# A change to a kernel

A Trainium2 kernel in raw Bass. Each change is traced through the code before it is run; then its result is given, and at the end why.

## The inputs

The reference program's inputs, by name, type and shape:

~~~text
x: float32 [16, 128, 256]
ctx_2048: float32 [16, 128, 256]
itok_BxS_0_1023: int32 [16, 128]
L0_attn_W_qkv: float32 [768, 256]
L0_attn_W_o: float32 [256, 256]
L0_xattn_W_kvc: float32 [256, 64]
L0_xattn_W_dq: float32 [256, 96]
L0_xattn_W_uq: float32 [96, 2048]
L0_xattn_W_qr: float32 [96, 1024]
L0_xattn_W_uk: float32 [64, 2048]
L0_xattn_W_kr: float32 [64, 64]
L0_xattn_W_uv: float32 [64, 2048]
L0_xattn_W_o: float32 [2048, 256]
L0_ffn_gate_w: float32 [16, 256]
L0_ffn_w_gate: float32 [16, 256, 176]
L0_ffn_w_up: float32 [16, 256, 176]
L0_ffn_w_down: float32 [16, 176, 256]
L0_ffn_sw_gate: float32 [256, 352]
L0_ffn_sw_up: float32 [256, 352]
L0_ffn_sw_down: float32 [352, 256]
~~~

## The kernel

This version passes the check below. Parts that the changes do not touch are left out, as marked.

~~~python
from contextlib import ExitStack
import numpy as np
import concourse.bass as bass
from concourse import mybir
ALU = mybir.AluOpType
ACT = mybir.ActivationFunctionType
AX = mybir.AxisListType
F32 = mybir.dt.float32
BF16 = mybir.dt.bfloat16
I32 = mybir.dt.int32
U32 = mybir.dt.uint32
P = 128
TILES, CM = 16, 256
CC = CM // P
H, HD = 16, 16
VW = 32
KVC, QC, R = 64, 96, 64
# ... lines 18 to 23 left out
ROWW = CM + E + 1
NTOK = TILES * P
# ... lines 26 to 31 left out
def layer(nc, io, y_out):
    ctx = ExitStack()
    with ctx:
        def sb(name, shape, dt=F32):
            return ctx.enter_context(nc.sbuf_tensor(name, shape, dt))
        def sem(name):
            return ctx.enter_context(nc.semaphore(name))
        slots_dram = nc.dram_tensor("slots_dram", (E * CAP, ROWW), F32, kind="Internal").ap()
        y_dram = [nc.dram_tensor(f"y{n}_dram", (NTOK + P, CM), F32, kind="Internal").ap() for n in range(2)]
# ... lines 41 to 49 left out
        earlier = sb("earlier", [P, P], BF16)
        ones_bf = sb("ones_bf", [P, P], BF16)
        wqkv = sb("wqkv", [P, CC, 3 * CM])
# ... lines 53 to 62 left out
        xT = sb("xT", [P, CC, P])
# ... lines 64 to 73 left out
        qT = sb("qT", [P, 4, P])
        kT = sb("kT", [P, 4, P])
# ... lines 76 to 90 left out
        kk_o = sb("kk_o", [P, P])
        kr_cos = sb("kr_cos", [P, P])
        kr_sin = sb("kr_sin", [P, P])
        qcT = sb("qcT", [QC, P])
        v_b = sb("v_b", [P, KVC])
# ... lines 96 to 113 left out
        row = sb("row", [P, ROWW])
# ... lines 115 to 139 left out
        y_sb = sb("y_sb", [P, CM])
        ew = sb("ew", [P, D_RING, CC, 2 * EI])
# ... lines 142 to 144 left out
        exT = sb("exT", [P, 2, CC, P])
# ... lines 146 to 150 left out
        uqT = score_b[:, 0:12, :].rearrange("p a b -> p (a b)").rearrange("p (h q) -> p h q", q=QC)
        ukT = prob_b[:, 0:8, :].rearrange("p a b -> p (a b)").rearrange("p (h q) -> p h q", q=KVC)
        uvT = prob_b[:, 8:16, :].rearrange("p a b -> p (a b)").rearrange("p (h q) -> p h q", q=KVC)
# ... lines 154 to 165 left out
        bank = [ctx.enter_context(nc.psum_tensor(f"bank{i}", [P, 512], F32)) for i in range(8)]
        SA, SB, SC = bank[0:4], bank[4:7], bank[7]
# ... lines 168 to 180 left out
        (chain_a_rope, chain_a_att, chain_a_norm, chain_b_latent, chain_b_mask, chain_b_max, chain_b_att,
         chain_b_norm, chain_c_top, chain_c_choose, chain_c_slot, chain_c_mid, chain_d_mid, chain_e_norm) = (
            sem(f"chain_{n}") for n in ("a_rope", "a_att", "a_norm", "b_latent", "b_mask", "b_max", "b_att",
# ... lines 184 to 189 stand in the diff
        a_rs = sem("a_rs")
        a_qk = sem("a_qk")
        a_tr = sem("a_tr")
        a_qT = sem("a_qT")
        a_kT = sem("a_kT")
        a_score = sem("a_score")
# ... lines 196 to 207 left out
        a_x1 = sem("a_x1")
        b_keep = sem("b_keep")
        b_in_psum = sem("b_in_psum")
# ... lines 211 to 216 stand in the diff
        b_nope = sem("b_nope")
        b_mask = sem("b_mask")
        b_score_psum = sem("b_score_psum")
# ... lines 220 to 224 left out
        b_av = sem("b_av")
        b_attT = sem("b_attT")
        b_wo = sem("b_wo")
        b_res = sem("b_res")
# ... lines 229 to 248 left out
        c_y = sem("c_y")
        y_out_s = sem("y_out_s")
# ... lines 251 to 259 left out
        def at(eng, s, value):
            if not isinstance(value, int) or value > 0:
                eng.wait_ge(s, value)
# ... lines 263 to 299 left out
        def _(eng):
            chunked = "(c p) n -> p c n"
            def load_xT(t):
                eng.dma_start(xT[:, :, :], io["xT"][bass.ds(t, 1), :, :].rearrange(
# ... lines 304 to 307 left out
            load(wqkv, "wqkvT", wqkv_in)
# ... lines 309 to 329 left out
            for y in y_dram:
                eng.dma_start(y[NTOK:NTOK + P, :], empty_row[:, 0:CM]).then_inc(zeros_out, 16)
            def load_expert(i, k):
                e = D_RING * i + k
                at(eng, d_gu_psum, e - D_RING + 1 if not isinstance(i, int) or i else 0)
                eng.dma_start(ew[:, k, :, :], io["ew"][bass.ds(e, 1), :, :].rearrange(
                    "e (c p) n -> p (e c) n", p=P)).then_inc(ew_in[k], 16)
                at(eng, d_down, e - D_RING + 1 if not isinstance(i, int) or i else 0)
                eng.dma_start(ewd[:, k, :, :], io["ewd"][bass.ds(e, 1), :, :].rearrange(
                    "e (c p) n -> p (e c) n", c=2)).then_inc(ew_in[k], 16)
            def load_slots(i, k):
                e = D_RING * i + k
                at(eng, d_out, e - D_RING + 1 if not isinstance(i, int) or i else 0)
# ... lines 343 to 348 stand in the diff
                    load_xT(a)
                if b is not None:
                    at(eng, b_in_psum, b)
                    eng.dma_start(ctxT[:, :, :], io["ctxT"][bass.ds(b, 1), :, :].rearrange(
                        "b (c p) s -> p (b c) s", p=P)).then_inc(ctxT_in, 16)
                    at(eng, b_mask, 2 * b)
                    eng.dma_start(seg[:, :], io["seg"][bass.ds(b, 1), :].rearrange("b s -> s b"))\
                       .then_inc(seg_in, 16)
                if a is not None:
# ... lines 358 to 368 stand in the diff
            with eng.Fori(1, E // D_RING) as i:
                for k in range(D_RING):
                    load_expert(i, k)
# ... lines 372 to 376 left out
            for g in range(4):
                for n in range(2):
                    yv = y_dram[n][0:NTOK, :].rearrange(tokens, p=P, j=4)
# ... lines 380 to 385 left out
        def _(eng):
            def turn(out, in_):
                return eng.transpose(out, in_, ident[0:in_.shape[0], 0:in_.shape[0]])
            def a_project(t):
# ... lines 390 to 396 stand in the diff
                mm.then_inc(a_qkv, 1)
            def a_turn(t):
                if isinstance(t, int) and t == 0:
                    eng.wait_ge(const_in, 16 * 10)
                eng.wait_ge(a_qk, t + 1)
                at(eng, a_attT, t)
                for s in range(2):
                    for g in range(4):
# ... lines 405 to 419 stand in the diff
                for g in range(4):
                    for j in range(4):
                        mm = eng.matmul(SA[0][VW * j:VW * j + VW, P * g:P * g + P], v_a[:, 4 * g + j, :],
                                        prob_a[:, 4 * j + g, :], start=True, stop=True)
                mm.then_inc(a_av, 1)
            def a_turn_raw(t):
                eng.wait_ge(a_raw, t + 1)
                for g in range(4):
                    mm = turn(SA[2][:, P * g:P * g + P], att_raw[:, g, :])
                mm.then_inc(a_raw_turned, 1)
            def a_turn_out(t):
                eng.wait_ge(a_att, t + 1)
                for c in range(CC):
                    mm = turn(SA[3][:, P * c:P * c + P], att_a[:, P * c:P * c + P])
                mm.then_inc(a_attT_psum, 1)
            def a_out(t):
                if isinstance(t, int) and t == 0:
                    eng.wait_ge(wlate_in, 16 * 9)
                eng.wait_ge(a_attT, t + 1)
                for c in range(CC):
                    mm = eng.matmul(SA[1][:, 0:CM], att_aT[:, c, :], wo[:, c, :], start=c == 0, stop=c == CC - 1)
                mm.then_inc(a_wo, 1)
            def b_input(t):
                if isinstance(t, int) and t == 0:
                    eng.wait_ge(wlate_in, 16 * 9)
                    eng.wait_ge(wqk_sb, 2)
                    eng.wait_ge(wvo_sb, 4)
                eng.wait_ge(a_x1, t + 1)
                eng.wait_ge(ctxT_in, 16 * (t + 1))
                at(eng, b_pT, 4 * t)
                for c in range(CC):
                    turn(SB[2][:, P * c:P * c + P], x1[:, P * c:P * c + P])
                for c in range(CC):
                    mm = eng.matmul(SB[2][:, CM:CM + P], wkvc2[:, c, :], ctxT[:, c, :],
                                    start=c == 0, stop=c == CC - 1)
# ... lines 455 to 461 stand in the diff
                    eng.matmul(SB[0][:, P * (1 + s):P * (2 + s)], wkr2[:, s, :], kk_e[0:KVC, :],
                               start=True, stop=True)
                turn(SB[0][:, 3 * P:3 * P + KVC], kk_e[0:KVC, :]).then_inc(b_qc_psum, 1)
            def b_queries(t, half):
                eng.wait_ge(b_qc, t + 1)
                for use, bk in enumerate((SB[1], SB[2], SB[0])):
                    if half == 1:
# ... lines 469 to 474 stand in the diff
                        mm = eng.matmul(bk[:, P * j:P * j + P], w, qcT[:, :], start=True, stop=True)
                    mm.then_inc(b_q_psum, 1)
            def b_scores(t, g):
# ... lines 478 to 482 left out
                elif g == 3:
                    eng.wait_ge(b_score, 4 * t + 1)
                for j in range(4):
                    h = 4 * g + j
                    qq, kk = (qq_e, kk_e) if h % 2 == 0 else (qq_o, kk_o)
                    mm = eng.matmul(SB[(1 + g) % 3][:, P * j:P * j + P], qq[:, h // 2, :], kk[:, :],
                                    start=True, stop=True)
                mm.then_inc(b_score_psum, 1)
            def b_turn(t, g):
                eng.wait_ge(b_weights, 4 * t + g + 1)
                eng.wait_ge(b_score, 4 * t + min(g + 2, 4))
                if g == 3:
                    eng.wait_ge(b_pT, 4 * t + 1)
                for j in range(4):
                    mm = turn(SB[(2 + g) % 3][:, P * j:P * j + P], prob_b[:, 4 * g + j, :])
                mm.then_inc(b_pT_psum, 1)
            def b_values(t, half):
                eng.wait_ge(b_pT, 4 * t + 2 + 2 * half)
                for odd in range(2):
                    heads = prob_bT[:, 8 * half + odd:8 * half + 8:2, :]
# ... lines 503 to 514 stand in the diff
                for c in range(CC):
                    mm = turn(SC[:, P * c:P * c + P], x2[:, P * c:P * c + P])
                mm.then_inc(c_xT_psum, 1)
            def c_router(t):
                eng.wait_ge(c_xT, t + 1)
                for c in range(CC):
                    mm = eng.matmul(SC[:, 0:E], x2T[:, c, :], wgate[:, c, :], start=c == 0, stop=c == CC - 1)
                mm.then_inc(c_logit_psum, 1)
            def c_up(t, half):
                if half == 0:
                    eng.wait_ge(c_logit, t + 1)
                else:
                    eng.wait_ge(c_mid, 2 * t + 1)
                for c in range(CC):
                    mm = eng.matmul(SC[:, 0:2 * SH], x2T[:, c, :], wsh[:, c, 2 * SH * half:2 * SH * (half + 1)],
                                    start=c == 0, stop=c == CC - 1)
                mm.then_inc(c_gu_psum, 1)
# ... lines 532 to 548 left out
            def multiply_wqk():
                eng.wait_ge(wqk_in, 16 * 2)
                for h in range(H):
                    mm = eng.matmul(bank[4 + h // 8][0:QC, KVC * (h % 8):KVC * (h % 8) + KVC], uqT[:, h, :],
# ... lines 553 to 555 left out
            def multiply_wvo():
                eng.wait_ge(wvo_in, 16 * 4)
                for h in range(H):
# ... lines 559 to 562 left out
                    mm = eng.matmul(bank[(6, 7, 4, 5)[j // 2]][KVC * odd:KVC * odd + KVC, CM * (j % 2):CM * (j % 2) + CM],
                                    uvT[:, h, :], wox, start=True, stop=True)
                    if h % 4 == 3:
                        mm.then_inc(wvo_psum, 1)
# ... lines 567 to 627 stand in the diff
                if have(i, k, 0):
                    e = D_RING * i + k
                    eng.wait_ge(ex_in[k], 16 * (i + 1))
                    at(eng, d_xT, two_ago(e, i, 0))
                    for c in range(CC):
                        mm = turn(bank[k % 2][:, P * c:P * c + P], ex[:, k, P * c:P * c + P])
                    mm.then_inc(d_xT_psum, 1)
                if have(i, k, 1):
# ... lines 636 to 639 left out
                    for c in range(CC):
                        mm = eng.matmul(bank[2 + s % 2][:, 0:2 * EI], exT[:, s % 2, c, :], ew[:, s, c, :],
                                        start=c == 0, stop=c == CC - 1)
# ... lines 643 to 659 left out
            eng.wait_ge(c_y, TILES)
            run_experts(expert, eng)
        @block.scalar
        def _(eng):
            def a_value_copy(t):
                eng.wait_ge(a_qkv, t + 1)
                at(eng, a_av, t)
                eng.activation(v_a[:, :, 0:HD], SA[1][:, 0:CM].rearrange("p (h d) -> p h d", d=HD),
# ... lines 668 to 679 stand in the diff
                eng.wait_ge(a_av, t + 1)
                at(eng, a_raw_turned, t)
# ... lines 682 to 688 stand in the diff
                                   ACT.Exp, scale=SCALE_A).then_inc(a_exp, 1)
            def a_att_copy(t):
                eng.wait_ge(a_attT_psum, t + 1)
                at(eng, a_wo, t)
                eng.activation(att_aT[:, :, :], SA[3][:, 0:CM].rearrange("p (c q) -> p c q", q=P),
                               ACT.Copy).then_inc(a_attT, 1)
            def b_input_copy(t):
                eng.wait_ge(b_in_psum, t + 1)
                at(eng, b_qc_psum, t)
                at(eng, b_score_psum, 4 * t)
# ... lines 699 to 704 stand in the diff
                src = SB[0][:, :].rearrange("p (j q) -> p j q", q=P)
                eng.activation(qq_e[0:KVC, 4 * half:4 * half + 4, :], src[0:KVC], ACT.Copy)
                eng.activation(qq_o[KVC:2 * KVC, 4 * half:4 * half + 4, :], src[KVC:2 * KVC],
                               ACT.Copy).then_inc(b_nope, 1)
            def b_exps(t, g):
                eng.wait_ge(b_score, 4 * t + g + 1)
                at(eng, b_pT_psum, 4 * t)
                for j in range(4):
                    h = 4 * g + j
                    ins = eng.activation(prob_b[:, h, :], score_b[:, h, :], ACT.Exp, bias=negmax_b[:, h:h + 1],
                                         accum_out=den_b[:, h:h + 1])
                ins.then_inc(b_prob, 1)
            def b_prob_copy(t, g):
                eng.wait_ge(b_pT_psum, 4 * t + g + 1)
                at(eng, b_av, 2 * t)
                eng.activation(prob_bT[:, 4 * g:4 * g + 4, :], SB[(2 + g) % 3][:, :].rearrange(
                    "p (j q) -> p j q", q=P), ACT.Copy).then_inc(b_pT, 1)
            def b_att_copy(t, half):
                eng.wait_ge(b_av, 2 * t + half + 1)
                at(eng, b_wo, t)
                eng.activation(att_bT[:, 4 * half:4 * half + 4, :], SB[half][:, :].rearrange(
                    "p (j q) -> p j q", q=P), ACT.Copy).then_inc(b_attT, 1)
            def c_input_copy(t):
                eng.wait_ge(b_x2, t + 1)
                at(eng, c_sent, 16 * TOPK * t)
                at(eng, y_out_s, 32 * t)
                eng.activation(row[:, 0:CM], x2[:, :], ACT.Copy).then_inc(c_row, 1)
                eng.wait_ge(c_xT_psum, t + 1)
                at(eng, c_gu_psum, 2 * t)
                eng.activation(x2T[:, :, :], SC[:, 0:CM].rearrange("p (c q) -> p c q", q=P),
                               ACT.Copy).then_inc(c_xT, 1)
# ... lines 736 to 740 left out
            def c_gate_exp(t, half):
                eng.wait_ge(c_gu_psum, 2 * t + half + 1)
                at(eng, c_mid, 2 * t)
                eng.activation(sh_exp[:, half, :], SC[:, 0:SH], ACT.Tanh, scale=0.5).then_inc(c_gexp2, 1)
            def c_mid_copy(t):
                eng.wait_ge(c_midT_psum, t + 1)
                at(eng, c_down, t)
                eng.activation(sh_midT[:, 0:2, :], SC[:, 0:2 * P].rearrange("p (c q) -> p c q", q=P), ACT.Copy)
                eng.activation(sh_midT[0:SI - 2 * P, 2, :], SC[0:SI - 2 * P, 2 * P:3 * P],
                               ACT.Copy).then_inc(c_midT, 1)
            def copy_wqk():
                for b in range(2):
                    eng.wait_ge(wqk_psum, b + 1)
                    eng.activation(wqk[:, 512 * b:512 * b + 512], bank[4 + b][0:QC, :], ACT.Copy).then_inc(wqk_sb, 1)
            def copy_wvo():
                for n, b in enumerate((6, 7, 4, 5)):
                    eng.wait_ge(wvo_psum, n + 1)
                    eng.activation(wvo[:, 2 * n:2 * n + 2, :], bank[b][:, :].rearrange("p (j o) -> p j o", o=CM),
                                   ACT.Copy).then_inc(wvo_sb, 1)
            for dst, name in ((cos_a, "cos_a"), (sin_a, "sin_a"), (ident, "ident"), (cos_b, "cos_b"),
                              (sin_b, "sin_b"), (key_pos, "key_pos"), (slot_base, "slot_base"),
                              (expert_no, "expert_no"), (earlier, "earlier")):
                eng.dma_start(dst[:, :], io[name]).then_inc(const_in, 16)
# ... lines 764 to 813 stand in the diff
                    e = D_RING * i + k
                    eng.wait_ge(d_xT_psum, e + 1)
                    at(eng, d_gu_psum, two_ago(e, i, 0))
                    eng.activation(exT[:, k % 2, :, :], bank[k % 2][:, 0:CM].rearrange("p (c q) -> p c q", q=P),
                                   ACT.Copy).then_inc(d_xT, 1)
# ... lines 819 to 824 left out
                if have(i, k, 2):
# ... lines 826 to 828 left out
                    eng.activation(e_midT[:, s % 2, :, :], bank[4 + s % 2][0:EI // 2, 0:2 * P].rearrange(
                        "p (c q) -> p c q", q=P), ACT.Copy).then_inc(d_midT, 1)
            run_experts(expert, eng)
# ... lines 832 to 838 stand in the diff
                src = SA[0][:, :].rearrange(pairs, two=2)
                dst = qk_sin[:, :].rearrange(pairs, two=2)
# ... lines 841 to 843 left out
                then(eng.tensor_tensor(qk_rot[:, :], qk_cos[:, :], qk_sin[:, :], ALU.add))
                then(eng.tensor_tensor(qk_sq[:, :], qk_rot[:, :], qk_rot[:, :], ALU.mult))
                at(eng, a_rs, t)
                eng.tensor_reduce(qk_ss[:, :], qk_sq[:, :].rearrange("p (i d) -> p i d", d=HD), AX.X, ALU.add)\
                   .then_inc(a_ss, 1)
            def a_scale(t):
                eng.wait_ge(a_rs, t + 1)
                at(eng, a_tr, 2 * t)
                eng.tensor_tensor(qk_pad[:, :, 0:HD], qk_rot[:, :].rearrange("p (i d) -> p i d", d=HD),
                                  qk_rs[:, :, None].to_broadcast([P, 2 * H, HD]), ALU.mult).then_inc(a_qk, 1)
            def a_normalise(t):
                eng.wait_ge(a_raw_turned, t + 1)
                then = link(eng, chain_a_att, t)
                heads = SA[2][:, :].rearrange("p (h d) -> p h d", d=VW)
                then(eng.reciprocal(rec_a[:, :, None], heads[:, :, HD:HD + 1]))
                at(eng, a_attT_psum, t)
                eng.tensor_tensor(att_a[:, :].rearrange("p (h d) -> p h d", d=HD), heads[:, :, 0:HD],
                                  rec_a[:, :, None].to_broadcast([P, H, HD]), ALU.mult).then_inc(a_att, 1)
# ... lines 862 to 868 left out
            def a_residual(t):
                eng.wait_ge(a_wo, t + 1)
                eng.wait_ge(x_in_s, 16 * (t + 1))
                eng.tensor_tensor(res_a[:, :], SA[1][:, 0:CM], x_in[:, :], ALU.add).then_inc(a_res, 1)
                eng.wait_ge(a_res, t + 1)
# ... lines 874 to 891 stand in the diff
                    eng.wait_ge(b_q_psum, 6 * t + 3 * half + use + 1)
# ... lines 893 to 898 stand in the diff
                    eng.tensor_tensor(dst[rows, 4 * half:4 * half + 4, :].rearrange("p j q -> p (j q)"),
                                      qr_cos[rows, half, :], qr_sin[rows, half, :], ALU.add).then_inc(b_rope, 1)
            def b_window(t):
                eng.wait_ge(seg_in, 16 * (t + 1))
                at(eng, b_score, 4 * t)
                then = link(eng, chain_b_mask, 3 * t)
                then(eng.tensor_copy(seg_f[:, :], seg[:, :]))
                then(eng.tensor_scalar(mask_d[:, :], key_pos[:, :], seg_f[:, :], None, ALU.subtract))
                then(eng.tensor_scalar(mask_b[:, :], mask_d[:, :], 0.0, NEG, ALU.is_gt, ALU.mult))
                eng.tensor_scalar(mask_d[:, :], mask_d[:, :], -float(LOOKBACK), NEG, ALU.is_lt, ALU.mult)\
                   .then_inc(b_mask, 1)
                eng.wait_ge(b_mask, 2 * t + 1)
                eng.tensor_tensor(mask_b[:, :], mask_b[:, :], mask_d[:, :], ALU.add).then_inc(b_mask, 1)
                eng.wait_ge(b_mask, 2 * t + 2)
            def b_maxima(t, g):
                eng.wait_ge(b_score_psum, 4 * t + g + 1)
                at(eng, b_prob, 4 * t)
                then = link(eng, chain_b_max, 4 * t + g)
                alone(eng)
                for j in range(4):
                    h = 4 * g + j
                    ins = eng.tensor_tensor_reduce(score_b[:, h, :], SB[(1 + g) % 3][:, P * j:P * j + P],
                                                   mask_b[:, :], SCALE_B, -3.0e38, ALU.add, ALU.max,
                                                   max_b[:, h:h + 1])
                then(ins)
                eng.tensor_scalar(negmax_b[:, 4 * g:4 * g + 4], max_b[:, 4 * g:4 * g + 4], -1.0, None,
                                  ALU.mult).then_inc(b_score, 1)
            def b_weigh(t, g):
                eng.wait_ge(b_prob, 4 * t + g + 1)
                heads = slice(4 * g, 4 * g + 4)
# ... lines 929 to 931 left out
            def b_residual(t):
                eng.wait_ge(b_wo, t + 1)
                eng.wait_ge(b_keep, t + 1)
                eng.tensor_tensor(res_b[:, :], SB[0][:, 0:CM], x1_keep[:, :], ALU.add).then_inc(b_res, 1)
                eng.wait_ge(b_res, t + 1)
                at(eng, c_row, t)
                at(eng, c_xT_psum, t)
                norm("b", res_b, x2, link(eng, chain_b_norm, t), b_var, b_rstd, t, b_x2)
# ... lines 940 to 945 left out
            def c_choose(t):
# ... lines 947 to 956 left out
                for k in range(1, TOPK):
                    then(eng.scalar_tensor_tensor(chosen[:, k % 2, :], expert_no[:, :], top_nof[:, k:k + 1],
                                                  chosen[:, (k - 1) % 2, :], ALU.is_equal, ALU.add))
# ... lines 960 to 963 left out
                then(eng.tensor_reduce(wsum[:, 0:1], wsel[:, :], AX.X, ALU.add))
                then(eng.tensor_scalar(wsum[:, 1:2], wsum[:, 0:1], 1e-20, None, ALU.add))
                then(eng.reciprocal(wrec[:, :], wsum[:, 1:2]))
                at(eng, c_sent, 16 * TOPK * t)
                then(eng.tensor_scalar(row[:, CM:CM + E], wsel[:, :], wrec[:, :], None, ALU.mult))
                eng.tensor_scalar(row[:, ROWW - 1:ROWW].bitcast(I32), row[:, ROWW - 1:ROWW].bitcast(I32),
                                  float(P), None, ALU.add).then_inc(c_row, 1)
            def c_slots(t):
# ... lines 972 to 976 left out
                eng.tensor_tensor(seen_bf[:, :], seen_bf[:, :], chosen_bf[:, :], ALU.add)
# ... lines 978 to 981 left out
                eng.tensor_scalar(slot_no[:, :], slot8[:, :], -1.0, float(NOSLOT), ALU.mult, ALU.add)\
                   .then_inc(c_slot, 1)
            def c_middle(t, half):
                eng.wait_ge(c_gexp2, 2 * t + half + 1)
                then = link(eng, chain_c_mid, 2 * t + half)
                then(eng.scalar_tensor_tensor(sh_act[:, half, :], sh_exp[:, half, :], 1.0, SC[:, 0:SH],
                                              ALU.add, ALU.mult))
                at(eng, c_midT_psum, t)
                eng.scalar_tensor_tensor(sh_mid[:, SH * half:SH * half + SH], sh_act[:, half, :], 0.5,
                                         SC[:, SH:2 * SH], ALU.mult, ALU.mult).then_inc(c_mid, 1)
            def c_result(t):
                eng.wait_ge(c_down, t + 1)
                at(eng, y_out_s, 32 * t)
                eng.tensor_copy(y_sb[:, :], SC[:, 0:CM]).then_inc(c_y, 1)
# ... lines 996 to 998 left out
            eng.memset(v_a[:, :, HD:HD + 1], 1.0)
            eng.memset(ones_bf[:, :], 1.0).then_inc(dve_setup, 1)
            eng.wait_ge(dve_setup, 4)
            eng.wait_ge(const_in, 16 * 10)
            def step(a, b, c):
# ... lines 1004 to 1045 stand in the diff
                    e, s = D_RING * i + k - 1, (k - 1) % D_RING
                    b = bank[2 + s % 2]
                    eng.wait_ge(d_exp, e + 1)
                    then = link(eng, chain_d_mid, e)
                    then(eng.scalar_tensor_tensor(e_act[:, s % 2, :], e_exp[:, s % 2, :], 1.0, b[:, 0:EI],
                                                  ALU.add, ALU.mult))
# ... lines 1052 to 1054 left out
                if have(i, k, 3):
# ... lines 1056 to 1059 left out
                    eng.tensor_scalar(e_out[:, s % 2, :], bank[6 + s % 2][:, 0:CM], ex[:, s, bass.ds(e + CM, 1)],
                                      None, ALU.mult).then_inc(d_out, 1)
            run_experts(expert, eng)
            for g in range(4):
# ... lines 1064 to 1066 left out
                then(eng.tensor_tensor(fin, fin, fin_in[1][g], ALU.add))
# ... lines 1068 to 1080 left out
        def _(eng):
            def root(var_ap, eps_tile, out, chain, base, done_s, eps, scale=None):
                alone(eng)
                if scale is None:
                    ins = eng.tensor_scalar(eps_tile, var_ap, eps, None, ALU.add)
                else:
                    ins = eng.tensor_scalar(eps_tile, var_ap, scale, eps, ALU.mult, ALU.add)
# ... lines 1088 to 1090 left out
            def b_copy(t):
                eng.wait_ge(a_x1, t + 1)
                at(eng, b_res, t)
                alone(eng)
                eng.tensor_copy(x1_keep[:, :], x1[:, :]).then_inc(b_keep, 1)
            def a_root(t):
                eng.wait_ge(a_ss, t + 1)
                at(eng, a_qk, t)
                root(qk_ss[:, :], qk_ms[:, :], qk_rs[:, :], chain_a_rs, t, a_rs, RMS_EPS, 1.0 / HD)
# ... lines 1100 to 1114 left out
            def c_send(t):
                eng.wait_ge(c_slot, t + 1)
                eng.wait_ge(c_row, 2 * t + 2)
                if isinstance(t, int) and t == 0:
                    eng.wait_ge(zeros_out, 16 * (E + 2))
                alone(eng)
                for k in range(TOPK):
                    eng.indirect_dma_start(
                        out=slots_dram[:, :], out_offset=bass.IndirectOffsetOnAxis(ap=slot_no[:, k:k + 1], axis=0),
                        in_=row[:, :], in_offset=None, bounds_check=last_slot, oob_is_err=False)\
# ... lines 1125 to 1129 left out
            eng.wait_ge(pool_zeros, 2)
            def step(a, b, c):
                if b is not None:
# ... lines 1133 to 1139 stand in the diff
                if a is not None:
                    a_norm_root(a)
                if b is not None:
                    b_norm_root(b)
            run_steps(step, eng)
            def expert(i, k):
                if have(i, k, 3):
# ... lines 1147 to 1150 left out
                    eng.indirect_dma_start(
                        out=y_dram[s % 2][:, :],
                        out_offset=bass.IndirectOffsetOnAxis(ap=etok[:, s:s + 1], axis=0),
                        in_=e_out[:, s % 2, :], in_offset=None, bounds_check=last_row, oob_is_err=True,
                        compute_op=ALU.add).then_inc(d_added[s % 2], 16)
            eng.wait_ge(y_out_s, 32 * TILES)
# ... lines 1157 to 1160 left out
def _tables():
    pos = np.arange(P, dtype=np.float32)
    inv_a = (1.0 / np.float32(10000.0) ** (np.arange(0, HD, 2, dtype=np.float32) / np.float32(HD))).astype(np.float32)
    ang_a = np.repeat(pos[:, None] * inv_a[None, :], 2, axis=1)
    sign_a = np.tile(np.array([-1, 1], np.float32), HD // 2)
    half = R // 2
    inv_b = (1.0 / np.float32(10000.0) ** (np.arange(half, dtype=np.float32) / np.float32(half))).astype(np.float32)
    ang_b = np.tile((pos[:, None] * inv_b[None, :]).T, (4, 1))
    sign_b = np.tile(np.repeat(np.array([-1, 1], np.float32), half), 2)[:, None]
    p = np.arange(P)
    return {
        "ident": np.eye(P, dtype=np.float32),
        "cos_a": np.tile(np.cos(ang_a), (1, 2 * H)).astype(np.float32),
        "sin_a": np.tile(np.sin(ang_a) * sign_a, (1, 2 * H)).astype(np.float32),
# ... lines 1175 to 1223 left out
~~~

## The check

Each version is built for the chip and then run in the instruction-level simulator with its race detector on. The run must end, and the outputs must be finite and agree with the reference within bounds. A version can fail by a data race, a semaphore race, a deadlock, NaN or inf, wrong values, a read of memory that it has not written, or a refusal by the build. The simulator fills memory that was never written with NaN and refuses most reads of bytes that still belong to an earlier tile. The race detector takes semaphore waits and drains, with what follows from them, as order. Queue order serves between TensorE's matmuls and transposes, except in the row-tile case below; on another engine it does not order a compute instruction's write after an earlier compute instruction's read, whatever the distance. It also counts as data races, when nothing orders them, two engines on one PSUM bank and 32-partition quadrant, reads included; two matmuls from different row tiles of one tiling mode into one bank and quadrant; and two Pool instructions in which different Q7 cores both read or both write the same 16 partitions, the cores being counted from each operand's start partition. A wait on an engine's compute instruction covers its earlier compute instructions. Most reads of SBUF or PSUM bytes last written under another tensor's name are refused, padding included.

## Change 1, to the kernel above

~~~diff
--- before.py
+++ after.py
@@ -184,6 +184,7 @@
                                         "b_norm", "c_top", "c_choose", "c_slot", "c_mid", "d_mid", "e_norm"))
         chain_a_rs, chain_a_rstd, chain_b_rstd, chain_e_rstd, chain_seen = (
             sem(f"chain_{n}") for n in ("a_rs", "a_rstd", "b_rstd", "e_rstd", "seen"))
+        a_qk_psum = sem("a_qk_psum")
         a_qkv = sem("a_qkv")
         a_ss = sem("a_ss")
         a_v = sem("a_v")
@@ -211,6 +212,7 @@
         b_in = sem("b_in")
         b_qc_psum = sem("b_qc_psum")
         b_qc = sem("b_qc")
+        b_keys = sem("b_keys")
         b_q_psum = sem("b_q_psum")
         b_rot = sem("b_rot")
         b_rope = sem("b_rope")
@@ -343,6 +345,10 @@
                 eng.dma_start(ex[:, k, :], slots_dram[bass.ds(e * CAP, CAP), :]).then_inc(ex_in[k], 16)
             for k in range(D_RING):
                 load_expert(0, k)
+            def store_shared(t):
+                eng.wait_ge(c_y, t + 1)
+                eng.dma_start(y_dram[0][bass.ds(t * P, P), :], row[:, 0:CM]).then_inc(y_out_s, 16)
+                eng.dma_start(y_dram[1][bass.ds(t * P, P), :], y_sb[:, :]).then_inc(y_out_s, 16)
             def step(a, b, c):
                 if a is not None and not (isinstance(a, int) and a == 0):
                     at(eng, a_qkv, a)
@@ -358,11 +364,10 @@
                     at(eng, a_res, a)
                     eng.dma_start(x_in[:, :], io["x"][bass.ds(a, 1), :, :].rearrange("b s c -> (b s) c"))\
                        .then_inc(x_in_s, 16)
-                if c is not None:
-                    eng.wait_ge(c_y, c + 1)
-                    eng.dma_start(y_dram[0][bass.ds(c * P, P), :], row[:, 0:CM]).then_inc(y_out_s, 16)
-                    eng.dma_start(y_dram[1][bass.ds(c * P, P), :], y_sb[:, :]).then_inc(y_out_s, 16)
+                if c is not None and not (isinstance(c, int) and c == 0):
+                    store_shared(c - 1)
             run_steps(step, eng)
+            store_shared(TILES - 1)
             eng.wait_ge(c_sent, 16 * TOPK * TILES)
             for k in range(D_RING):
                 load_slots(0, k)
@@ -390,7 +395,9 @@
                 eng.wait_ge(xT_in, 16 * (t + 1))
                 at(eng, a_res, t)
                 for c in range(CC):
-                    eng.matmul(SA[0][:, :], xT[:, c, :], wqkv[:, c, 0:2 * CM], start=c == 0, stop=c == CC - 1)
+                    mm = eng.matmul(SA[0][:, :], xT[:, c, :], wqkv[:, c, 0:2 * CM], start=c == 0, stop=c == CC - 1)
+                mm.then_inc(a_qk_psum, 1)
+            def a_project_v(t):
                 for c in range(CC):
                     mm = eng.matmul(SA[1][:, 0:CM], xT[:, c, :], wqkv[:, c, 2 * CM:3 * CM],
                                     start=c == 0, stop=c == CC - 1)
@@ -405,15 +412,15 @@
                         heads = qk_pad[:, H * s + 4 * g:H * s + 4 * g + 4, :].rearrange("p h d -> p (h d)")
                         mm = turn(SA[2 + s][:, P * g:P * g + P], heads)
                     mm.then_inc(a_tr, 1)
-            def a_scores(t):
-                eng.wait_ge(a_qT, t + 1)
-                eng.wait_ge(a_kT, t + 1)
-                eng.wait_ge(a_v, t + 1)
-                for g in range(4):
-                    for j in range(4):
-                        rows = slice(32 * j, 32 * j + HD)
-                        mm = eng.matmul(SA[j][:, P * g:P * g + P], kT[rows, g, :], qT[rows, g, :],
-                                        start=True, stop=True)
+            def a_scores(t, g):
+                if g == 0:
+                    eng.wait_ge(a_qT, t + 1)
+                    eng.wait_ge(a_kT, t + 1)
+                    eng.wait_ge(a_v, t + 1)
+                for j in range(4):
+                    rows = slice(32 * j, 32 * j + HD)
+                    mm = eng.matmul(SA[j][:, P * g:P * g + P], kT[rows, g, :], qT[rows, g, :],
+                                    start=True, stop=True)
                 mm.then_inc(a_score, 1)
             def a_values(t):
                 eng.wait_ge(a_masked, 4 * t + 4)
@@ -455,7 +462,7 @@
                 mm.then_inc(b_in_psum, 1)
             def b_latent(t):
                 eng.wait_ge(b_in, t + 1)
-                at(eng, b_attT, 2 * t)
+                at(eng, b_res, t)
                 for c in range(CC):
                     eng.matmul(SB[0][0:QC, 0:P], wdq[:, c, :], x1T[:, c, :], start=c == 0, stop=c == CC - 1)
                 for s in range(2):
@@ -469,6 +476,8 @@
                         eng.wait_ge(b_rot, 4 * t + 1 + use) if use < 2 else eng.wait_ge(b_nope, 2 * t + 1)
                     elif use == 0:
                         at(eng, b_attT, 2 * t)
+                    elif use == 2:
+                        eng.wait_ge(b_keys, t + 1)
                     for j in range(4):
                         pair = slice(P * (4 * half + j), P * (4 * half + j) + P)
                         w = wqk[:, pair] if use == 2 else wqr[:, use, pair]
@@ -503,12 +512,13 @@
                     mm = eng.matmul(SB[half][KVC * odd:KVC * odd + KVC, :].rearrange("p (j q) -> p j q", q=P),
                                     v_b[:, :], heads, start=True, stop=True)
                 mm.then_inc(b_av, 1)
-            def b_out(t):
-                eng.wait_ge(b_attT, 2 * t + 2)
-                for j in range(H // 2):
+            def b_out(t, half):
+                eng.wait_ge(b_attT, 2 * t + half + 1)
+                for j in range(4 * half, 4 * half + 4):
                     mm = eng.matmul(SB[0][:, 0:CM], att_bT[:, j, :], wvo[:, j, :],
                                     start=j == 0, stop=j == H // 2 - 1)
-                mm.then_inc(b_wo, 1)
+                if half == 1:
+                    mm.then_inc(b_wo, 1)
             def c_turn(t):
                 eng.wait_ge(b_x2, t + 1)
                 at(eng, c_y, t)
@@ -567,61 +577,69 @@
             def step(a, b, c):
                 if a is not None:
                     a_project(a)
+                if b is not None:
+                    b_input(b)
+                if a is not None:
+                    a_project_v(a)
                 if b is None and c is None:
                     multiply_wqk()
                 if b is not None:
-                    b_input(b)
+                    b_latent(b)
                 if c is not None:
                     c_turn(c)
                 if b is not None:
-                    b_latent(b)
+                    b_queries(b, 0)
                 if c is not None:
                     c_router(c)
                 if b is not None:
-                    b_queries(b, 0)
-                if c is not None:
-                    c_up(c, 0)
-                if b is not None:
                     b_queries(b, 1)
-                if a is not None:
-                    a_turn(a)
-                if b is not None:
                     b_scores(b, 0)
                     b_scores(b, 1)
-                if a is not None:
-                    a_scores(a)
+                if c is not None:
+                    c_up(c, 0)
+                if a is not None:
+                    a_turn(a)
+                if b is not None:
+                    b_scores(b, 2)
+                    b_scores(b, 3)
+                if a is not None:
+                    a_scores(a, 0)
+                    a_scores(a, 1)
+                if b is not None:
+                    b_turn(b, 0)
+                if a is not None:
+                    a_scores(a, 2)
+                    a_scores(a, 3)
                 if b is None and c is None:
                     multiply_wvo()
+                if b is not None:
+                    b_turn(b, 1)
                 if c is not None:
                     c_up(c, 1)
-                if b is not None:
-                    b_scores(b, 2)
-                    b_scores(b, 3)
-                    b_turn(b, 0)
-                    b_turn(b, 1)
-                if a is not None:
-                    a_values(a)
                 if b is not None:
                     b_turn(b, 2)
                     b_turn(b, 3)
+                if a is not None:
+                    a_values(a)
+                if b is not None:
+                    b_values(b, 0)
+                if a is not None:
+                    a_turn_raw(a)
+                if b is not None:
+                    b_values(b, 1)
                 if c is not None:
                     c_ranks(c)
                 if a is not None:
-                    a_turn_raw(a)
-                if b is not None:
-                    b_values(b, 0)
+                    a_turn_out(a)
+                if b is not None:
+                    b_out(b, 0)
+                if a is not None:
+                    a_out(a)
+                if b is not None:
+                    b_out(b, 1)
                 if c is not None:
                     c_turn_mid(c)
-                if a is not None:
-                    a_turn_out(a)
-                if b is not None:
-                    b_values(b, 1)
-                if c is not None:
                     c_out(c)
-                if a is not None:
-                    a_out(a)
-                if b is not None:
-                    b_out(b)
             eng.wait_ge(wqkv_in, 16)
             run_steps(step, eng)
             def expert(i, k):
@@ -668,12 +686,12 @@
                                ACT.Copy).then_inc(a_v, 1)
             def a_q_copy(t):
                 eng.wait_ge(a_tr, 2 * t + 1)
-                at(eng, a_score, t)
+                at(eng, a_score, 4 * t)
                 eng.activation(qT[:, :, :], SA[2][:, :].rearrange("p (g q) -> p g q", q=P),
                                ACT.Copy).then_inc(a_qT, 1)
             def a_k_copy(t):
                 eng.wait_ge(a_tr, 2 * t + 2)
-                at(eng, a_score, t)
+                at(eng, a_score, 4 * t)
                 eng.activation(kT[:, :, :], SA[3][:, :].rearrange("p (g q) -> p g q", q=P),
                                ACT.Copy).then_inc(a_kT, 1)
             def a_raw_copy(t):
@@ -682,7 +700,7 @@
                 eng.activation(att_raw[:, :, :], SA[0][:, :].rearrange("p (g q) -> p g q", q=P),
                                ACT.Copy).then_inc(a_raw, 1)
             def a_exps(t):
-                eng.wait_ge(a_score, t + 1)
+                eng.wait_ge(a_score, 4 * t + 4)
                 at(eng, a_av, t)
                 for j in range(4):
                     eng.activation(prob_a[:, 4 * j:4 * j + 4, :], SA[j][:, :].rearrange("p (g q) -> p g q", q=P),
@@ -699,6 +717,12 @@
                 eng.activation(x1T[:, :, :], SB[2][:, 0:CM].rearrange("p (c q) -> p c q", q=P), ACT.Copy)
                 eng.activation(kk_e[0:KVC, :], SB[2][0:KVC, CM:CM + P], ACT.Copy)
                 eng.activation(kk_o[KVC:2 * KVC, :], SB[2][KVC:2 * KVC, CM:CM + P], ACT.Copy).then_inc(b_in, 1)
+            def b_latent_copy(t):
+                eng.wait_ge(b_qc_psum, t + 1)
+                at(eng, b_q_psum, 6 * t)
+                at(eng, b_av, 2 * t)
+                eng.activation(qcT[:, :], SB[0][0:QC, 0:P], ACT.Copy)
+                eng.activation(v_b[:, :], SB[0][:, 3 * P:3 * P + KVC], ACT.Copy).then_inc(b_qc, 1)
             def b_nope_copy(t, half):
                 eng.wait_ge(b_q_psum, 6 * t + 3 * half + 3)
                 at(eng, b_score_psum, 4 * t)
@@ -764,50 +788,53 @@
             eng.dma_start(row[:, ROWW - 1:ROWW].bitcast(I32), io["token_no"]).then_inc(const_in, 16)
             eng.wait_ge(dve_setup, 4)
             def step(a, b, c):
+                if b is not None:
+                    b_input_copy(b)
                 if a is not None:
                     a_value_copy(a)
                 if b is None and c is None:
                     copy_wqk()
                 if b is not None:
-                    b_input_copy(b)
+                    b_latent_copy(b)
                 if c is not None:
                     c_input_copy(c)
+                if b is not None:
+                    b_nope_copy(b, 0)
+                if c is not None:
                     c_router_exp(c)
                 if b is not None:
-                    b_nope_copy(b, 0)
+                    b_nope_copy(b, 1)
+                    b_exps(b, 0)
                 if c is not None:
                     c_gate_exp(c, 0)
-                if b is not None:
-                    b_nope_copy(b, 1)
                 if a is not None:
                     a_q_copy(a)
                     a_k_copy(a)
                 if b is not None:
-                    b_exps(b, 0)
                     b_exps(b, 1)
-                if a is not None:
-                    a_exps(a)
-                if c is not None:
-                    c_gate_exp(c, 1)
-                if b is not None:
                     b_exps(b, 2)
                     b_prob_copy(b, 0)
                     b_exps(b, 3)
                     b_prob_copy(b, 1)
+                if a is not None:
+                    a_exps(a)
+                if b is not None:
+                    b_prob_copy(b, 2)
+                if c is not None:
+                    c_gate_exp(c, 1)
+                if b is not None:
+                    b_prob_copy(b, 3)
                 if b is None and c is None:
                     copy_wvo()
                 if a is not None:
                     a_raw_copy(a)
                 if b is not None:
-                    b_prob_copy(b, 2)
-                    b_prob_copy(b, 3)
                     b_att_copy(b, 0)
+                    b_att_copy(b, 1)
+                if a is not None:
+                    a_att_copy(a)
                 if c is not None:
                     c_mid_copy(c)
-                if a is not None:
-                    a_att_copy(a)
-                if b is not None:
-                    b_att_copy(b, 1)
             run_steps(step, eng)
             def expert(i, k):
                 if have(i, k, 0):
@@ -832,7 +859,7 @@
         @block.vector
         def _(eng):
             def a_rope(t):
-                eng.wait_ge(a_qkv, t + 1)
+                eng.wait_ge(a_qk_psum, t + 1)
                 then = link(eng, chain_a_rope, 3 * t)
                 pairs = "p (i two) -> p i two"
                 eng.tensor_tensor(qk_cos[:, :], SA[0][:, :], cos_a[:, :], ALU.mult)
@@ -874,18 +901,14 @@
                 at(eng, b_keep, t)
                 at(eng, b_in_psum, t)
                 norm("a", res_a, x1, link(eng, chain_a_norm, t), a_var, a_rstd, t, a_x1)
-            def b_latent_copy(t):
-                eng.wait_ge(b_qc_psum, t + 1)
-                at(eng, b_q_psum, 6 * t)
-                at(eng, b_av, 2 * t)
+            def b_rotate_keys(t):
+                eng.wait_ge(b_qc, t + 1)
                 at(eng, b_score_psum, 4 * t)
                 then = link(eng, chain_b_latent, t)
-                eng.tensor_copy(qcT[:, :], SB[0][0:QC, 0:P])
-                eng.tensor_copy(v_b[:, :], SB[0][:, 3 * P:3 * P + KVC])
                 eng.tensor_tensor(kr_cos[:, :], SB[0][:, P:2 * P], cos_b[:, :], ALU.mult)
                 then(eng.tensor_tensor(kr_sin[:, :], SB[0][:, 2 * P:3 * P], sin_b[:, :], ALU.mult))
                 eng.tensor_tensor(kk_e[R:2 * R, :], kr_cos[R:2 * R, :], kr_sin[R:2 * R, :], ALU.add)
-                eng.tensor_tensor(kk_o[0:R, :], kr_cos[0:R, :], kr_sin[0:R, :], ALU.add).then_inc(b_qc, 1)
+                eng.tensor_tensor(kk_o[0:R, :], kr_cos[0:R, :], kr_sin[0:R, :], ALU.add).then_inc(b_keys, 1)
             def b_rotate(t, half):
                 at(eng, b_rope, 4 * t)
                 for use, dst, tab, bk in ((0, qr_cos, cos_b, SB[1]), (1, qr_sin, sin_b, SB[2])):
@@ -893,6 +916,7 @@
                     eng.tensor_tensor(dst[:, half, :].rearrange("p (j q) -> p j q", q=P),
                                       bk[:, :].rearrange("p (j q) -> p j q", q=P),
                                       tab[:, None, :].to_broadcast([P, 4, P]), ALU.mult).then_inc(b_rot, 1)
+            def b_rotate_add(t, half):
                 eng.wait_ge(b_rot, 4 * t + 2 * half + 2)
                 at(eng, b_score_psum, 4 * t)
                 for dst, rows in ((qq_e, slice(R, 2 * R)), (qq_o, slice(0, R))):
@@ -1004,42 +1028,42 @@
                 if a is not None:
                     a_rope(a)
                 if b is not None:
-                    b_latent_copy(b)
+                    b_rotate_keys(b)
+                    b_window(b)
+                    b_rotate(b, 0)
                 if c is not None:
                     c_logits(c)
                 if b is not None:
-                    b_rotate(b, 0)
-                if c is not None:
-                    c_choose(c)
+                    b_rotate_add(b, 0)
+                    b_rotate(b, 1)
+                    b_maxima(b, 0)
                 if a is not None:
                     a_scale(a)
+                if b is not None:
+                    b_rotate_add(b, 1)
+                    b_maxima(b, 1)
                 if c is not None:
                     c_middle(c, 0)
                 if b is not None:
-                    b_rotate(b, 1)
-                if b is not None:
-                    b_window(b)
-                    b_maxima(b, 0)
-                    b_maxima(b, 1)
                     b_weigh(b, 0)
-                if c is not None:
-                    c_middle(c, 1)
-                if b is not None:
+                    b_maxima(b, 2)
                     b_weigh(b, 1)
-                    b_maxima(b, 2)
                     b_maxima(b, 3)
                     b_weigh(b, 2)
                     b_weigh(b, 3)
                 if c is not None:
+                    c_choose(c)
+                    c_middle(c, 1)
+                if a is not None:
+                    a_normalise(a)
+                if c is not None:
                     c_slots(c)
                 if a is not None:
-                    a_normalise(a)
-                if a is not None:
                     a_residual(a)
+                if b is not None:
+                    b_residual(b)
                 if c is not None:
                     c_result(c)
-                if b is not None:
-                    b_residual(b)
             run_steps(step, eng)
             def expert(i, k):
                 if have(i, k, 1):
@@ -1133,7 +1157,6 @@
                     b_copy(b)
                 if a is not None:
                     a_root(a)
-                if a is not None:
                     a_causal(a)
                 if c is not None:
                     c_send(c)
~~~

### Trace

1. Hunks in order.
 - New semaphores `a_qk_psum`, `b_keys`.
 - Sync: `store_shared(c - 1)` replaces the store of tile c; one more call follows the steps.
 - PE: `a_project` split, V part (SA[1], bank 1) moved behind `b_input`.
 - PE: `a_scores` by group, `a_score` now 4 per tile.
 - PE: `b_latent` waits `b_res` instead of `b_attT`; `b_queries` gains a `b_keys` wait; `b_out` by half.
 - PE, ACT, DVE and Pool step orders changed.
 - ACT takes `qcT`, `v_b` copies from SB[0] (bank 4); DVE keeps `b_rotate_keys`.
 - DVE: `a_rope` waits `a_qk_psum`; `b_rotate_add` split from `b_rotate`.

2. Does delayed storing block anything? `c_input_copy(t)` and `c_result(t)` wait `y_out_s` 32t, which needs `store_shared(t-1)`, issued in sync step c=t. Ahead of it stand `a_qkv` a, `b_in_psum` b, `b_mask` 2b, `a_res` a, all counts of the preceding tile, and `c_y` t, from the preceding step. At t=0 no wait and no store; t=1 wants 32, supplied by store 0; t=15 wants 480. The last store follows `run_steps`. `c_send`'s `isinstance(t, int) and t == 0` indicates tile 0 is peeled. Store t cannot issue before `c_y` t+1, after the 32t wait, so no later increment can fill it. `row` and `y_sb` stay guarded.

3. Split projection. `mm.then_inc(a_qk_psum, 1)` fires once per tile after bank 0 is complete; `a_rope` waits t+1. PE goes on to bank 1 while DVE reads bank 0: no conflict. Bank 1's earlier reader is `a_residual(t-1)`, covered by `at(eng, a_res, t)`. `a_value_copy` still waits `a_qkv`, and `load_xT` as well, so `xT` survives both halves. DVE reuse of `qk_cos` and `qk_rot` is ordered through `a_res` and PE.

4. `a_score` counts: tile 0 gives 4, tile 5 ends at 24. `a_exps` wants 4t+4; the Q and K copies want 4t. All printed readers are rescaled. The four row tiles of one group write four different banks, so the row-tile conflict the Trainium skill's PSUM page warns of does not arise. Groups 1 to 3 need no wait beyond group 0's `a_qT`, `a_kT`, `a_v`.

5. Bank 4 in `b_latent`. Its last user is `b_out(t-1)`, read by `b_residual`; `at(eng, b_res, t)` covers it, and `b_wo` behind it covers `b_attT` 2t. ACT copies columns 0:128 and 384:448 after `b_qc_psum`; DVE reads columns 128:384 only after `b_qc`, so the two readers do not meet. PE rewrites bank 4 at use 2 of half 0, after `eng.wait_ge(b_keys, t + 1)`, whose signal ends the DVE adds. `kk_e` and `kk_o` rope rows are therefore ready before scores. Next-tile writes of `kr_cos` follow `b_qc`, behind PE's earlier `b_keys` wait. `qcT` and `v_b` keep `b_q_psum` 6t and `b_av` 2t.

6. Banks 4 to 6 through attention. Scores g=0..3 use banks 5, 6, 4, 5; turns use 6, 4, 5, 6. Turn 0 waits `b_score` 4t+2, covering maxima 1 on bank 6; turn 1 waits 4t+3 for bank 4; turn 2 waits 4t+4 for bank 5; turn 3 waits `b_pT` 4t+1. Values 0 (bank 4) waits `b_pT` 4t+2, values 1 (bank 5) 4t+4. `b_out(0)` writes bank 4 after `b_attT` 2t+1, so `b_att_copy(0)` has read it. `a_out` between the halves opens a group in bank 1, not bank 4, so its `first_mm` leaves the open sum alone.

7. Does `b_maxima(0)` ahead of `b_rotate_add(b, 1)` deadlock? `b_scores(0)` uses heads 0..3, pair indexes 0 and 1, written by half 0. It overwrites bank 5, whose DVE read is `b_rotate(1)`, already issued. Data and banks thus need nothing of the second add. The opening waits of `b_scores` are left out: a demand for `b_rope` 4t+4 there would stall, while a wait by half would not. Scores 2 and 3 come after `a_turn`, which waits `a_qk`; `a_scale` stands just ahead of the second add, so no printed line closes a cycle.

8. Remaining cross waits. `c_up(0)` wants `c_logit`; DVE `c_logits` precedes `b_rotate_add(0)`, and PE `c_router` precedes `b_queries(1)`. ACT reaches `c_router_exp` after `b_nope_copy(0)`, whose use 2 needs `b_keys`, already early on DVE. `c_middle(0)` needs `c_gate_exp(0)`, after `b_exps(0)`, after maxima 0: satisfied. `b_exps(1)` follows the Q and K copies, fed by `a_turn`. `b_exps(3)` needs maxima 3, which needs weigh 1 and `b_prob` 4t+2: satisfied. `b_prob_copy(2)` needs turn 2 behind `c_up(1)`, which needs only `c_mid` 2t+1.

9. Tail. `a_values` needs Pool's `a_causal`, ahead of `c_send`. `c_ranks` comes after `a_turn_raw`; DVE `a_normalise` precedes `c_slots` and needs only `a_turn_raw`. `a_norm_root` sits after `c_send`, which needs `c_slots`; DVE issues `c_slots` before `a_residual`. `b_residual` before `c_result` waits `b_wo`, and PE's `c_turn_mid` follows `b_out(1)`. ACT's `c_mid_copy` is last, matching PE. No cycle.

10. Late `c_choose`: may the next router exponentials overwrite its input? ACT's next `c_input_copy` waits `b_x2`, produced by DVE after `c_choose`, so that is ordered. `x2` is rewritten after `c_xT_psum` t, and the ACT row copy is covered through `c_xT` and the logits.

11. Every printed access traced is ordered and no printed cycle appears. The riskiest new access is PE's use 2 write into bank 4 while keys are rotated, closed by `eng.wait_ge(b_keys, t + 1)`. The remaining risk is a deadlock over the unseen `b_scores` waits. The forecast is a pass.

Verdict before the run: it passes the check (chance of passing: 75 in 100).

### Result

The version passed the check.

## Why change 1 passed

A near version failed with a data race:

~~~text
PsumBankConflict: PSUM bank conflict (core 0): DVE READ(bank4) and the earlier Activation READ(bank4) both use PSUM bank 4, partitions 0-31, and nothing orders them: the earlier instruction is Activation instruction #31 and engine DVE is only synchronized with Activation instructions through #28.
Prior Instruction I-1372 : ACT Activation out=[dt.float32@v_b_set:[[64, 128], [1, 64]]] in=[dt.float32@bank4_set+384:[[512, 128], [1, 64]], 0, 1, 0] func=ActivationFunctionType.Copy  update:S[b_qc]++1
[cut]
~~~

From that version to this one:

~~~diff
--- before.py
+++ after.py
@@ -463,5 +463,5 @@
             def b_latent(t):
                 eng.wait_ge(b_in, t + 1)
-                at(eng, b_attT, 2 * t)
+                at(eng, b_res, t)
                 for c in range(CC):
                     eng.matmul(SB[0][0:QC, 0:P], wdq[:, c, :], x1T[:, c, :], start=c == 0, stop=c == CC - 1)
@@ -903,5 +903,5 @@
                 norm("a", res_a, x1, link(eng, chain_a_norm, t), a_var, a_rstd, t, a_x1)
             def b_rotate_keys(t):
-                eng.wait_ge(b_qc_psum, t + 1)
+                eng.wait_ge(b_qc, t + 1)
                 at(eng, b_score_psum, 4 * t)
                 then = link(eng, chain_b_latent, t)
~~~

The easiest break is bank 4 just after `b_latent`. The change moves the copies of `qcT` and `v_b` from DVE to ACT, while DVE still reads columns 128 to 383 of that bank for the key rotation. Before the change DVE did both, so no second engine read it there. Now `eng.wait_ge(b_qc, t + 1)` holds DVE until ACT's last copy, which increments `b_qc`.

The near version waited on `b_qc_psum`, which releases both readers together. Its message names the pair: the DVE read of bank 4 and the ACT copy into `v_b` from `bank4_set+384`, which updates `b_qc`. Different columns do not help. By the check's rule and the Trainium skill's PSUM page, two engines on one bank and quadrant conflict, reads included.

The other differing line, `at(eng, b_res, t)`, guards `b_residual(t-1)`'s read of bank 4 before `b_latent(t)` overwrites it. In the kernel before the change `c_turn` preceded `b_latent` on PE, and its `b_x2` wait covered that read. The change puts `b_latent` first, and DVE now runs `a_residual` before `b_residual`, as it did before, so `a_x1` does not cover the read. With `b_attT` alone a second conflict is likely (not run separately).

PE's later overwrite waits `b_keys`.

On a chip. No chip run of this version is shown, and a pass in the simulator leaves that open.

The trace in hindsight. The forecast was right. Step 5 decided it: it checked the order of the two bank 4 readers through `b_qc`, the reuse through `b_res`, and the PE overwrite through `b_keys`. It did not say that `c_turn` had covered the reuse before.

Step 1 is false in naming Pool among the engines whose step order changed: the Pool hunk only deletes a second `if a is not None:`, and `a_root` still precedes `a_causal`. Step 9 is false in "needs only `a_turn_raw`": `a_normalise` also has `at(eng, a_attT_psum, t)`, a count met by the preceding tile, so no cycle follows.

Step 7 rested on the left-out opening waits of `b_scores`. The result settles that doubt: the run ended, so they close no cycle in this order.

To carry over. When a change moves part of one engine's reads of a PSUM bank and quadrant to another engine, check that one of the two readers waits for the other's completion and not merely for the matmul. When PE blocks are reordered, check which earlier block's wait had covered the reuse of the bank.
